# A change to a kernel

A Trainium2 kernel in raw Bass. Each change is traced through the code before it is run; then its result is given, and at the end why.

## The inputs

The reference program's inputs, by name, type and shape:

~~~text
x: float32 [2, 128, 256]
ctx_1024: float32 [2, 2048, 128]
mask_BxS2_bf1: bool [2, 2048]
L0_xattn_Wq: float32 [256, 2048]
L0_xattn_Wk: float32 [128, 1024]
L0_xattn_Wv: float32 [128, 1024]
L0_xattn_Wo: float32 [2048, 256]
L0_attn_w_q: float32 [256, 2048]
L0_attn_w_kv: float32 [256, 1024]
L0_attn_w_dense: float32 [2048, 256]
L0_ffn_gate_w: float32 [256, 16]
L0_ffn_expert_bias: float32 [16]
L0_ffn_shared_gate_w: float32 [256, 128]
L0_ffn_shared_up_w: float32 [256, 128]
L0_ffn_shared_down_w: float32 [128, 256]
L0_ffn_experts_gate_up: float32 [16, 256, 256]
L0_ffn_experts_down: float32 [16, 128, 256]
~~~

## The kernel

This version passes the check below. Parts that the changes do not touch are left out, as marked.

~~~python
from contextlib import ExitStack
import concourse.bass as bass
from concourse import mybir
ALU = mybir.AluOpType
ACT = mybir.ActivationFunctionType
AX = mybir.AxisListType
F32 = mybir.dt.float32
F32R = mybir.dt.float32r
U8 = mybir.dt.uint8
BF16 = mybir.dt.bfloat16
P = 128
NEG = -1e38
FAR = 3e38
EPS = 1e-5
def after(eng, sem, value):
    if not isinstance(value, int) or value > 0:
        eng.wait_ge(sem, value)
def later(g):
    return not isinstance(g, int) or g > 0
def perceiver_layer(nc, x, ctx_tokens, key_mask, xq_w, xk_w, xv_w, xo_w, sq_w, skv_w, sd_w,
                    gate_w, expert_bias, sh_gate_w, sh_up_w, sh_down_w, ex_gu_w, ex_down_w, out):
    B, T, H = x.shape
    _, KEYS, VIS = ctx_tokens.shape
    assert B == 2 and T == P and VIS == P and H == 2 * P
    HB = H // P
    XH = xq_w.shape[1] // P
    G = xk_w.shape[1] // P
    J = XH // G
    NBLK = KEYS // P
    CH = 512
    NCH = KEYS // CH
    SCALE = float(P) ** -0.5
    SH = sq_w.shape[1] // P
    R = skv_w.shape[1] // (2 * P)
    HR = SH // R
    E = gate_w.shape[1]
    F = ex_down_w.shape[1]
    RING = 4
    assert J == 2 and NCH == 4 and HR == 4 and F == P and E % RING == 0
    QD = 4
# ... lines 41 to 60 left out
    with ExitStack() as stack:
        def sb(name, shape, dt=F32):
            return stack.enter_context(nc.sbuf_tensor(name, shape, dt))
        def sem(name):
            return stack.enter_context(nc.semaphore(name))
        resid = sb("resid", [P, B, H])
        xn = sb("xn", [P, B, H])
        xnT_hi = sb("xnT_hi", [P, HB, B * T], F32R)
        xnT_lo = sb("xnT_lo", [P, HB, B * T], F32R)
# ... lines 70 to 90 left out
        wo = sb("wo", [P, J, H])
# ... lines 92 to 113 left out
        xnT = ones[:].rearrange("p (k t) -> p k t", k=HB)
# ... lines 115 to 118 left out
        wq2 = blocks0[:, 0:1024]
# ... lines 120 to 124 left out
        wq2_hi, wq2_lo = parts_hi[:, 0:1024], parts_lo[:, 0:1024]
        spare = pT[1].rearrange("p q j k t -> p (q j k t)")
        wq2_b_hi, wq2_b_lo = spare[:, 0:1024], spare[:, 1024:2048]
        wq2_of = ((wq2, wq2_hi, wq2_lo), (wq2_b, wq2_b_hi, wq2_b_lo))
        wk2_hi, wk2_lo = (v[:, 1024:1280].rearrange("p (k e) -> p k e", k=HB) for v in (parts_hi, parts_lo))
# ... lines 130 to 135 stand in the diff
        gu_hi, gu_lo = (
            v[:].rearrange("p b i d -> p (b i d)")[:, 0:RING * HB * 2 * F].rearrange("p (s n) -> p s n", s=RING)
            for v in (ctx_hi, ctx_lo))
# ... lines 139 to 143 left out
        q2T = work[:, 0:1024].rearrange("p (h t) -> p h t", h=HR)
        k2T = work[:, 1024:1280]
        v2 = work[:, 1280:1536].rearrange("p (b d) -> p b d", b=B)
        p2 = work[:, 1536:2560].rearrange("p (b h k) -> p b h k", b=B, h=HR)
# ... lines 148 to 157 left out
        pair = [stack.enter_context(nc.psum_tensor(f"pair{i}", [P, PAIR], F32)) for i in range(2)]
        rest_banks = [stack.enter_context(nc.psum_tensor(f"bank{i}", [P, CH], F32)) for i in range(4, 8)]
        bank = [pair[i // 2][:, i % 2 * CH:(i % 2 + 1) * CH] for i in range(4)] + [v[:] for v in rest_banks]
        X_BANK = bank[0:2]
        O_BANK = [bank[4][:, p * J * T:(p + 1) * J * T] for p in range(B)]
        O_FINAL = bank[3][:, 0:J * T]
        YO_BANK, WQK_BANK, Q_BANK = bank[5], bank[6], bank[7]
        D_LAST = (bank[7], bank[1])
        TURN2_LAST = (bank[0], bank[2])
        CTX_BANK = [bank[i] for i in (2, 3, 4, 5, 4, 5, 4, 5)]
        TURN_BANK = [bank[i] for i in (7, 6, 0, 1, 7, 6, 0, 1)]
        FIRST_BANK = [bank[i] for i in (7, 6, 4, 5, 7, 6, 5, 4)]
# ... lines 170 to 181 left out
        ld_ctx = [sem(f"ld_ctx{i}") for i in range(B * NCH)]
# ... lines 183 to 187 left out
        xnT_psum, xnT_hi_ready, xnT_ready = sem("xnT_psum"), sem("xnT_hi_ready"), sem("xnT_ready")
        xnT_whole = sem("xnT_whole")
# ... lines 190 to 203 left out
        av, final_av = sem("av"), sem("final_av")
# ... lines 205 to 211 left out
            sem("out_psum"), sem("added"))
        ld_wq2, ld_wkv2, ld_wd2 = [sem(f"ld_wq2_{i}") for i in range(2)], sem("ld_wkv2"), sem("ld_wd2")
        ld_wd2_last = sem("ld_wd2_last")
# ... lines 215 to 221 stand in the diff
        qa_ready, qb_ready, k2_ready, v2_ready = sem("qa_ready"), sem("qb_ready"), sem("k2_ready"), sem("v2_ready")
        s2_psum, s2_masked, s2_negmax, s2_exps, s2_rden, s2_probs = (
            sem("s2_psum"), sem("s2_masked"), sem("s2_negmax"), sem("s2_exps"), sem("s2_rden"), sem("s2_probs"))
# ... lines 225 to 242 left out
        def _(sp):
# ... lines 244 to 256 left out
            def load_o(g):
                after(sp, wo_ready, g)
                sp.dma_start(wv[:], xv_v[g]).then_inc(ld_wv, 16)
                sp.dma_start(wo[:], xo_v[g]).then_inc(ld_wo, 16)
# ... lines 261 to 281 left out
            def move_blocks(g, p):
                after(sp, av, 4 * (2 * g + p - 1))
# ... lines 284 to 296 left out
            for g in range(G - 3, G):
# ... lines 298 to 300 left out
                if g == G - 1:
                    load_o(g)
                move_blocks(g, 0)
# ... lines 304 to 320 stand in the diff
                    dst, done = wd2, ld_wd2
                sp.dma_start(dst.rearrange("p (h n) -> p h n", h=HR), sd_v[r]).then_inc(done, 16)
            sp.wait_ge(landed[1], 256 * (G - 1))
# ... lines 324 to 355 left out
        def _(pool):
# ... lines 357 to 371 left out
            def rest(dst, src, hi, ready):
                pool.tensor_tensor(dst, src, hi.bitcast(F32), ALU.subtract).then_inc(ready, 1)
# ... lines 374 to 381 left out
            def rest_p(u, p, c):
                pool.wait_ge(pT_hi_ready, 4 * (u - 1) + c + 1)
                part = chunk(p, c)
                rest(part, part.bitcast(F32), hi_slot(c), pT_lo_ready)
# ... lines 386 to 393 left out
            def ctx_rest(b):
                pool.wait_ge(ctx_hi_ready, NCH * (b + 1))
                rest(ctx_lo[:, b].rearrange("p i d -> p (i d)"), ctx_raw[:, b * KEYS:(b + 1) * KEYS],
                     ctx_hi[:, b].rearrange("p i d -> p (i d)"), ctx_lo_ready)
            def mask(b):
                pool.wait_ge(ld_mask[b], 16)
                for k in range(NCH):
                    pool.tensor_scalar(mask_bias[:, b, k * CH:(k + 1) * CH].rearrange("p (i q) -> p i q", q=P),
                                       mask8[:, b].rearrange("p (q i) -> p i q", i=NBLK)[:, 4 * k:4 * k + 4, :],
                                       -1.0, -NEG, ALU.add, ALU.mult).then_inc(mask_ready, 1)
# ... lines 404 to 409 stand in the diff
            rest_wq(2)
            ctx_rest(1)
# ... lines 412 to 417 left out
            for g in range(G - 2, G):
                beats(g, False)
# ... lines 420 to 430 stand in the diff
                rest(wd2_lo, wd2, wd2_hi, wd2_ready)
            def normalise(r):
                for b in range(B):
# ... lines 434 to 441 stand in the diff
            split_q(1)
            power(1, 1)
            split_k(1)
            normalise(0)
            split_q(2)
            split_k(2)
            def split_expert(i, s):
                pool.wait_ge(gu_hi_ready, RING * i + s + 1)
                rest(gu_lo[:, s], ring_gu[:, s].rearrange("p k f -> p (k f)"), gu_hi[:, s], gu_ready)
            for r in range(1, R - 2):
                normalise(r)
                split_q(r + 2)
                split_k(r + 2)
# ... lines 455 to 460 left out
            def split_down(first):
                pool.wait_ge(dn_hi_ready, RING)
                two = slice(first, first + 2)
                pool.tensor_tensor(dn_lo[:, two], ring_dn[:, two], dn_hi[:, two].bitcast(F32),
                                   ALU.subtract).then_inc(dn_ready, 2)
# ... lines 466 to 475 left out
        def _(pe):
# ... lines 477 to 480 left out
            def ctx_chunk(c):
                p, k = divmod(c, NCH)
                pe.wait_ge(ld_ctx[c], 16)
                if c >= 4:
                    pe.wait_ge(ctxT_lo_ready, c - 1)
                for i in range(4):
                    blk = p * NBLK + 4 * k + i
                    last = pe.transpose(CTX_BANK[c][:, i * P:(i + 1) * P], ctx_raw[:, blk * P:(blk + 1) * P], ident[:])
                last.then_inc(ctxT_psum, 1)
            def xn_transpose(b, n, dst):
                pe.wait_ge(xn_ready, B * n + (b if n else 1 - b) + 1)
                for k in range(HB):
                    last = pe.transpose(dst[:, k * P:(k + 1) * P], xn[:, b, k * P:(k + 1) * P], ident[:])
                last.then_inc(xnT_psum, 1)
            def wk_transpose(g):
                pe.wait_ge(ld_wk, 16 * (g + 1))
                after(pe, qk_lo_ready, 2 * g)
                pe.transpose(WQK_BANK[:, 0:P], wk[:], ident[:]).then_inc(wkT_psum if later(g) else wkT0_psum, 1)
            def q_project(g, j):
                if j == 0:
                    pe.wait_ge(wq_ready, g)
                for k in range(HB):
                    cols = slice(j * P, (j + 1) * P)
                    last = product(Q_BANK.rearrange("p (b j t) -> p j b t", b=B, j=J)[:, j],
# ... lines 505 to 507 left out
                if j == J - 1:
                    last.then_inc(q_psum, 1)
            def q_fold(g):
                pe.wait_ge(wkT_ready, g)
                pe.wait_ge(q_ready, g)
                product(WQK_BANK[:], (wkT_hi[:], wkT_lo[:]), (qT_hi[:], qT_lo[:]), True, True).then_inc(qk_psum, 1)
            def score(g, m):
                p, j, h = m // 4, m // 2 % 2, m % 2
                if m % 4 == 0:
                    pe.wait_ge(qk_hi_ready, 2 * g + p + 1)
                    pe.wait_ge(qk_lo_ready, 2 * g + p + 1)
                after(pe, masked, BEATS * g + m - 1)
                for i in range(2):
                    keys = slice((2 * h + i) * CH, (2 * h + i + 1) * CH)
                    dst = bank[2 * (m % 2) + i]
                    last = product(dst, (qk_hi[:, p, j], qk_lo[:, p, j]), (ctxT_hi[:, p, keys], ctxT_lo[:, p, keys]),
                                   True, True)
                last.then_inc(scores, 1)
            def attend(u, p, c):
                pe.wait_ge(pT_lo_ready, 4 * (u - 1) + c + 1)
                dst = O_BANK[p].rearrange("p (j q t) -> p j q t", j=J, q=QD)
                for i in range(4):
                    blk = 4 * c + i
                    last = product(dst, (ctx_hi[:, p, blk], ctx_lo[:, p, blk]),
                                   (hi_block(c, i), lo_block(p, blk)), blk == 0, blk == NBLK - 1)
                last.then_inc(av, 1)
            def attend_blocks(first, end):
                dst = O_BANK[0].rearrange("p (j q t) -> p j q t", j=J, q=QD)
                for blk in range(first, end):
# ... lines 537 to 541 left out
                    last = product(dst, (ctx_hi[:, 0, blk], ctx_lo[:, 0, blk]), (hi_block(c, i), lo_block(0, blk)),
# ... lines 543 to 545 left out
            def y_project(n, g):
                pe.wait_ge(wv_ready, g + 1)
                pe.wait_ge(oT_ready, n + 1)
                after(pe, added, 2 * n)
                product(YO_BANK[:, 0:J * T], (wv_hi[:], wv_lo[:]), (oT_hi[:], oT_lo[:]),
                        True, True).then_inc(y_psum, 1)
            def out_project(n, g):
                pe.wait_ge(wo_ready, g + 1)
                pe.wait_ge(yT_ready, n + 1)
                for j in range(J):
                    rows = slice(j * T, (j + 1) * T)
                    last = product(YO_BANK[:, j * H:(j + 1) * H], (yT_hi[:, rows], yT_lo[:, rows]),
                                   (wo_hi[:, j], wo_lo[:, j]), True, True)
                last.then_inc(out_psum, 1)
            def v_turn():
                pe.wait_ge(ld_wv, 16 * G)
                pe.wait_ge(masked, NB)
                pe.transpose(bank[2][:, 0:P], wv[:], ident[:]).then_inc(vo_psum, 1)
# ... lines 564 to 568 left out
            def vo_project(n):
# ... lines 570 to 572 left out
                for j in range(J):
                    rows = slice(j * T, (j + 1) * T)
                    last = product(YO_BANK[:, j * H:(j + 1) * H], (oT_hi[:, rows], oT_lo[:, rows]),
                                   (wq_hi[:, j], wq_lo[:, j]), True, True)
                last.then_inc(out_psum, 1)
# ... lines 578 to 607 left out
            def q0_project(b):
                pe.wait_ge(xnT_whole, 2 - b)
                for j in range(J):
                    for k in range(HB):
                        last = pe.matmul(Q_BANK[:, (b * J + j) * T:(b * J + j + 1) * T], wq[:, k, j * P:(j + 1) * P],
                                         xnT[:, k, b * T:(b + 1) * T], start=(k == 0), stop=(k == HB - 1))
                last.then_inc(q0_psum[b], 1)
            def q0_fold(b):
                pe.wait_ge(wkT0_ready, 1)
                pe.wait_ge(q0_ready[b], 1)
                cols = slice(b * J * T, (b + 1) * J * T)
                pe.matmul(WQK_BANK[:, cols], wkT0, q0[:, cols], start=True, stop=True
                          ).then_inc(qk_psum if b == 0 else qk0_psum, 1)
            def score_half(m, i):
                dst = bank[2 * (m % 2) + i]
# ... lines 623 to 625 left out
            def turn_first(f):
                j, c = f // 4, f % 4
                pe.wait_ge(exps, j + 1)
                if f == 1:
                    pe.wait_ge(qk_lo_ready, 2)
                if f in (2, 3):
                    pe.wait_ge(ctxT_lo_ready, NCH + f + 1)
                if f >= 4:
                    pe.wait_ge(first_ready, (1, 2, 4, 3)[f - 4])
                for i in range(4):
                    cols = slice((4 * c + i) * P, (4 * c + i + 1) * P)
                    last = pe.transpose(FIRST_BANK[f][:, i * P:(i + 1) * P], probs[:, j, cols], ident[:])
                last.then_inc(turned if c == 3 else first_psum, 1)
            def attend_first(first, end):
                pe.wait_ge(first_ready, 2 * J * 2)
                dst = O_BANK[0].rearrange("p (j t) -> p j t", j=J)
                for blk in range(first, end):
                    last = pe.matmul(dst, ctx_raw[:, blk * P:(blk + 1) * P], first_pT[:, :, blk, :],
                                     start=(blk == 0), stop=(blk == NBLK - 1))
                    if blk % 4 == 3:
                        last.then_inc(av, 1)
# ... lines 647 to 654 left out
            ctx_chunk(0)
            q0_fold(1)
            ctx_chunk(1)
# ... lines 658 to 661 left out
            score_half(0, 0)
            ctx_chunk(2)
            ctx_chunk(3)
# ... lines 665 to 686 stand in the diff
            turn_first(5)
            score(0, 6)
            turn_first(6)
            turn_first(7)
# ... lines 691 to 695 left out
            score(0, 7)
            q_fold(1)
            attend_first(0, 4)
            score(1, 0)
            score(1, 1)
            attend_first(4, 10)
            score(1, 2)
# ... lines 703 to 717 stand in the diff
            attend(1, 1, 1)
            with pe.Fori(2, G - 1) as g:
                for m in range(BEATS):
                    beat(g, m, True, True, True)
            def turn_final(f):
# ... lines 723 to 728 left out
                for i in range(4):
                    cols = slice((4 * c + i) * P, (4 * c + i + 1) * P)
                    last = pe.transpose(TURN_BANK[f][:, i * P:(i + 1) * P], probs[:, j, cols], ident[:])
                last.then_inc(final_psum, 1)
            def attend_final(c):
                pe.wait_ge(final_lo_ready, 4 + c + 1)
                dst = O_FINAL.rearrange("p (j t) -> p j t", j=J)
                for i in range(4):
                    blk = 4 * c + i
                    last = product(dst, (ctx_hi[:, 1, blk], ctx_lo[:, 1, blk]),
                                   (ctxT_hi[:, :, blk * P:(blk + 1) * P], ctxT_lo[:, :, blk * P:(blk + 1) * P]),
                                   blk == 0, blk == NBLK - 1)
                last.then_inc(final_av, 1)
            for m in range(BEATS - 1):
                beat(G - 1, m, False, True, True)
            score(G - 1, BEATS - 1)
# ... lines 745 to 747 left out
            out_project(LAST - 3, G - 2)
            attend(LAST - 2, 1, 2)
            QA, QB, KV, D_BANK = bank[0], bank[1], bank[2], bank[7]
            SC, PC = bank[3:5], bank[5:7]
            XT = [(xnT_hi[:, k, :], xnT_lo[:, k, :]) for k in range(HB)]
            def keep_warm(where, count):
                for _ in range(count):
                    pe.matmul(where, pT_hi[:, 0, 0:P], pT_hi[:, 0, 0:CH], start=True, stop=True)
            def query(r, head, cols, done):
                dst, h = (QA, QB)[head // 2], head % 2
                _, hi, lo = wq2_of[r % 2]
                for k in range(HB):
                    at = (k * HR + head) * P
                    last = product(dst[:, h * B * T + cols.start:h * B * T + cols.stop],
                                   (hi[:, at:at + P], lo[:, at:at + P]),
# ... lines 763 to 794 stand in the diff
                    if h == HR // 2:
                        pe.wait_ge(qb_ready if r or b else first_qb_ready, r + 1)
                    mm = pe.matmul(SC[b][:, h * P:(h + 1) * P], q2T[:, h, b * T:(b + 1) * T],
# ... lines 798 to 803 left out
            def dense2(r):
                pe.wait_ge(wd2_ready, r + 1)
                for b in range(B):
                    pe.wait_ge(c2_ready, 2 * r + b + 1)
                    for h in range(HR):
                        cols = slice(h * P, (h + 1) * P)
                        mm = product(D_BANK[:, b * H:(b + 1) * H], (c2_hi[:, b, cols], c2_lo[:, b, cols]),
                                     (wd2_hi[:, h * H:(h + 1) * H], wd2_lo[:, h * H:(h + 1) * H]),
                                     h == 0, h == HR - 1)
# ... lines 813 to 828 left out
            def turn2(r, b):
                pe.wait_ge(s2_probs, 2 * r + b + 1)
                dst = TURN2_LAST[b] if isinstance(r, int) and r == R - 1 else PC[b]
# ... lines 832 to 863 left out
            both, of = slice(0, B * T), [slice(b * T, (b + 1) * T) for b in range(B)]
# ... lines 865 to 869 left out
            y_project(LAST - 2, G - 2)
            vo_product()
            attend_final(1)
            out_project(LAST - 2, G - 2)
            attend_final(2)
            attend_final(3)
            attend_blocks(0, 3)
            vo_project(LAST - 1)
# ... lines 878 to 902 stand in the diff
            last_group2()
            keep_warm(QA, 5)
            xn_transpose(0, 2, bank[2])
            keep_warm(QA, 1)
            xn_transpose(1, 2, bank[5])
            keep_warm(QA, 2)
            def gate_up(i, s):
                m = RING * i + s
                pe.wait_ge(gu_ready, m + 1)
                after(pe, h_ready, m - 1)
                for half in range(2):
                    for k in range(HB):
                        at = (2 * k + half) * F
                        mm = product(GU[s % 2][:, half * B * T:(half + 1) * B * T],
                                     (gu_hi[:, s, at:at + F], gu_lo[:, s, at:at + F]), XT[k], k == 0, k == HB - 1)
                mm.then_inc(gu_psum, 1)
            def down(i, s):
# ... lines 920 to 922 left out
                after(pe, added3, B * (m - (RING if isinstance(m, int) else 2) + 1))
# ... lines 924 to 929 left out
            for b in range(B):
                pe.wait_ge(xnT_whole, 2 * B + b + 1)
# ... lines 932 to 935 left out
            pe.wait_ge(xnT_ready, 3 * B)
# ... lines 937 to 957 left out
        def _(act):
            act.preload_act_table(ACT.Exp)
            def ctx_chunk(c):
                b, k = divmod(c, NCH)
                act.wait_ge(ctxT_psum, c + 1)
                act.activation(ctxT_hi[:, b, k * CH:(k + 1) * CH], CTX_BANK[c][:], ACT.Copy).then_inc(ctxT_hi_ready, 1)
            def ctx_round(c):
                b, k = divmod(c, NCH)
                act.wait_ge(ld_ctx[c], 16)
                act.activation(ctx_hi[:, b, 4 * k:4 * k + 4].rearrange("p i d -> p (i d)"),
                               ctx_raw[:, c * CH:(c + 1) * CH], ACT.Copy).then_inc(ctx_hi_ready, 1)
            def xnT_copy(b, n, src):
                act.wait_ge(xnT_psum, B * n + b + 1)
                rows = src[:, 0:HB * P].rearrange("p (k t) -> p k t", k=HB)
                act.activation(xnT_hi[:, :, b * T:(b + 1) * T], rows, ACT.Copy).then_inc(xnT_hi_ready, 1)
                return rows
            def xnT_copy_whole(b, n, rows):
                act.wait_ge(xnT_ready, B * n + b + 1)
                act.activation(xnT[:, :, b * T:(b + 1) * T], rows, ACT.Copy).then_inc(xnT_whole, 1)
            def wkT_copy(g):
                act.wait_ge(wkT_psum, g)
                act.activation(wkT_hi[:], WQK_BANK[:, 0:P], ACT.Copy).then_inc(wkT_hi_ready, 1)
# ... lines 980 to 982 left out
            def fold_copy(g, p):
                if p == 0 and not later(g):
                    act.wait_ge(qk0_psum, 1)
                elif p == 0 or not later(g):
                    act.wait_ge(qk_psum, g + 1)
                if p == 1:
                    act.wait_ge(qk_lo_ready, 2 * g + 1)
                b = 1 - p
                after(act, scores, BEATS * (g - 1) + 4 * (p + 1))
                act.activation(qk_hi[:, p].rearrange("p j t -> p (j t)"), WQK_BANK[:, b * J * T:(b + 1) * J * T],
                               ACT.Copy).then_inc(qk_hi_ready, 1)
            def wq_round(g):
                after(act, q_psum, g - 1)
                act.wait_ge(ld_wq, 16 * (g + 1))
                act.activation(wq_hi[:], wq[:], ACT.Copy).then_inc(wq_hi_ready, 1)
            def o_round(g):
# ... lines 999 to 1002 left out
                act.activation(wo_hi[:], wo[:], ACT.Copy).then_inc(wo_hi_ready, 1)
# ... lines 1004 to 1008 left out
            def p_round(g, p, c):
                u = 2 * g + p
                if c == 0:
                    act.wait_ge(landed[p], 256 * (g + p))
                after(act, av, 4 * (u - 1) + c + 1 if not isinstance(u, int) or u else 0)
                act.activation(hi_slot(c), chunk(p, c).bitcast(F32), ACT.Copy).then_inc(pT_hi_ready, 1)
            def oT_copy(n, src, p, done, count):
                if isinstance(n, int):
                    act.wait_ge(some_key_ready, p + 1)
                act.wait_ge(done, count)
                act.activation(oT_hi[:], src, ACT.Copy, scale=some_key[:, p]).then_inc(oT_hi_ready, 1)
            def yT_copy(n):
                act.wait_ge(y_psum, n + 1)
                act.activation(yT_hi[:], YO_BANK[:, 0:J * T], ACT.Copy).then_inc(yT_hi_ready, 1)
# ... lines 1023 to 1059 left out
            def copy_first(f):
                j, c = f // 4, f % 4
                if c == 3:
                    act.wait_ge(turned, j + 1)
                else:
                    act.wait_ge(first_psum, 3 * j + c + 1)
                act.activation(first_pT[:, j, 4 * c:4 * c + 4].rearrange("p k t -> p (k t)"),
                               FIRST_BANK[f], ACT.Copy).then_inc(first_ready, 1)
            for b in (1, 0):
                act.wait_ge(xnT_psum, 2 - b)
                act.activation(xnT[:, :, b * T:(b + 1) * T],
                               X_BANK[b][:, 0:HB * P].rearrange("p (k t) -> p k t", k=HB),
                               ACT.Copy).then_inc(xnT_whole, 1)
            act.wait_ge(wkT0_psum, 1)
            act.activation(wkT0, WQK_BANK[:, 0:P], ACT.Copy).then_inc(wkT0_ready, 1)
            def q0_copy(b):
                act.wait_ge(q0_psum[b], 1)
                cols = slice(b * J * T, (b + 1) * J * T)
                act.activation(q0[:, cols], Q_BANK[:, cols], ACT.Copy).then_inc(q0_ready[b], 1)
            q0_copy(1)
            ctx_chunk(0)
            fold_copy(0, 0)
            ctx_chunk(1)
            q0_copy(0)
            act.wait_ge(xnT_whole, B)
            act.activation(xnT_hi[:].rearrange("p k t -> p (k t)"), xnT[:].rearrange("p k t -> p (k t)"),
                           ACT.Copy).then_inc(xnT_hi_ready, B)
# ... lines 1087 to 1107 stand in the diff
            q_copy(1)
            wkT_copy(1)
            wq_round(2)
            ctx_round(NCH)
            ctx_round(NCH + 1)
            fold_copy(1, 0)
            exp_row(0, 3)
            fold_copy(1, 1)
            ctx_round(NCH + 2)
            ctx_round(NCH + 3)
            o_round(0)
# ... lines 1119 to 1132 stand in the diff
            with act.Fori(2, G - 2) as g:
                group(g, True, True, True)
            group(G - 2, False, True, True)
            group(G - 1, False, False, True, last=True)
# ... lines 1137 to 1142 left out
            act.activation(wk[:], bank[2][:, 0:P], ACT.Copy).then_inc(vT_ready, 1)
            p_round(G - 1, 0, 0)
            oT_unit(LAST - 2, 1)
            p_round(G - 1, 0, 1)
            yT_copy(LAST - 2)
            act.wait_ge(vo_psum, 2)
# ... lines 1149 to 1160 stand in the diff
            act.wait_ge(ld_wq2[1], 16)
            act.activation(wq2_b_hi, wq2_b, ACT.Copy).then_inc(wq2_hi_ready, 1)
            QA, KV, PC = bank[0], bank[2], bank[5:7]
            def q_half(cols):
                return QA[:].rearrange("p (h t) -> p h t", h=2)[:, :, cols]
            def copy_q(r):
                after(act, s2_psum, 2 * r)
                act.wait_ge(qa_psum, r + 1)
                act.activation(q2T[:, 0:2].rearrange("p h t -> p (h t)"), QA[:], ACT.Copy).then_inc(qa_ready, 1)
            def copy_k(r):
                act.wait_ge(kv2_psum, r + 1)
                act.activation(k2T, KV[:, 0:B * T], ACT.Copy).then_inc(k2_ready, 1)
            def exps2(r, b):
                act.wait_ge(s2_negmax, 2 * r + b + 1)
                for h in range(HR):
                    act.activation(p2[:, b, h], p2[:, b, h], ACT.Exp, bias=nm2[:, b, h:h + 1],
                                   accum_out=ds2[:, b, h:h + 1]).then_inc(s2_exps, 1)
            def copy_c(r, b):
                after(act, c2_ready, 2 * (r - 1) + b + 1)
# ... lines 1180 to 1193 left out
            def group2(r, before, behind):
# ... lines 1195 to 1210 left out
                        act.activation(dn_hi[:, s], ring_dn[:, s], ACT.Copy).then_inc(dn_hi_ready, 1)
                if behind:
                    copy_k(r + 1)
# ... lines 1214 to 1228 stand in the diff
            act.wait_ge(kv2_psum, 1)
            act.activation(k2T[:, T:2 * T], KV[:, T:2 * T], ACT.Copy).then_inc(k2_ready, 1)
            group2(0, False, True)
# ... lines 1232 to 1234 left out
            def silu(m, s):
                after(act, h_ready, m - 1)
                act.wait_ge(gu_psum, m + 1)
                act.activation(sg[:, s % 2], GU[s % 2][:, 0:B * T], ACT.Silu).then_inc(silu_ready, 1)
            for b in range(B):
                act.wait_ge(xnT_psum, 2 * B + b + 1)
                rows = (bank[2], bank[5])[b][:, 0:HB * P].rearrange("p (k t) -> p k t", k=HB)
                act.activation(xnT[:, :, b * T:(b + 1) * T], rows, ACT.Copy).then_inc(xnT_whole, 1)
                act.activation(xnT_hi[:, :, b * T:(b + 1) * T], rows, ACT.Copy).then_inc(xnT_hi_ready, 1)
            act.wait_ge(logits, 1)
            act.activation(sc.rearrange("p b e -> p (b e)"), bank[6][:, 0:B * E], ACT.Exp,
# ... lines 1246 to 1275 left out
        def _(dve):
# ... lines 1277 to 1283 left out
            def norm_apply(b, n):
                dve.wait_ge(ln_pow, B * n + (b if n else 1 - b) + 1)
                after(dve, xnT_psum, B * (n - 1) + b + 1)
                dve.tensor_scalar(xn[:, b, :], resid[:, b, :], meanvar[:, b, 0:1], rstd[:, b],
                                  ALU.subtract, ALU.mult).then_inc(xn_ready, 1)
            def xnT_rest(b, n, src):
                dve.wait_ge(xnT_hi_ready, B * n + b + 1)
                dve.tensor_tensor(xnT_lo[:, :, b * T:(b + 1) * T], src[:, 0:HB * P].rearrange("p (k t) -> p k t", k=HB),
                                  xnT_hi[:, :, b * T:(b + 1) * T].bitcast(F32), ALU.subtract).then_inc(xnT_ready, 1)
            def ctx_chunk(c):
                b, k = divmod(c, NCH)
                dve.wait_ge(ctxT_hi_ready, c + 1)
                cols = slice(k * CH, (k + 1) * CH)
                dve.tensor_tensor(ctxT_lo[:, b, cols], CTX_BANK[c][:], ctxT_hi[:, b, cols].bitcast(F32),
                                  ALU.subtract).then_inc(ctxT_lo_ready, 1)
            def fold_rest(g, p):
                b = 1 - p
                dve.wait_ge(qk_hi_ready, 2 * g + p + 1)
                dve.tensor_tensor(qk_lo[:, p].rearrange("p j t -> p (j t)"), WQK_BANK[:, b * J * T:(b + 1) * J * T],
                                  qk_hi[:, p].bitcast(F32).rearrange("p j t -> p (j t)"),
                                  ALU.subtract).then_inc(qk_lo_ready, 1)
            def rest_of(lo, src, hi, hi_ready, count, ready):
                dve.wait_ge(hi_ready, count + 1)
                dve.tensor_tensor(lo[:], src[:, 0:lo.shape[1]], hi[:].bitcast(F32), ALU.subtract).then_inc(ready, 1)
            def wkT_rest(g):
                rest_of(wkT_lo, WQK_BANK, wkT_hi, wkT_hi_ready, g - 1, wkT_ready)
            def q_rest(g):
                rest_of(qT_lo, Q_BANK, qT_hi, q_hi_ready, g - 1, q_ready)
# ... lines 1312 to 1319 left out
            def mask_pair(g, m):
# ... lines 1321 to 1325 left out
                if not isinstance(g, int):
                    dve.wait_ge(mask_ready, B * NCH)
# ... lines 1328 to 1344 left out
            def oT_rest(n, src, p):
                dve.wait_ge(oT_hi_ready, n + 1)
                dve.scalar_tensor_tensor(oT_lo[:], src, some_key[:, p], oT_hi[:].bitcast(F32),
                                         ALU.mult, ALU.subtract).then_inc(oT_ready, 1)
# ... lines 1349 to 1391 left out
            def final_lo(f):
                dve.wait_ge(final_hi_ready, f + 1)
                dve.tensor_tensor(turned_block(f, 1), TURN_BANK[f], turned_block(f, 0).bitcast(F32),
                                  ALU.subtract).then_inc(final_lo_ready, 1)
            def odd_rest(c):
                dve.wait_ge(pT_hi_ready, 4 * (LAST - 2) + c + 1)
                part = chunk(0, c)
                dve.tensor_tensor(part, part.bitcast(F32), hi_slot(c).bitcast(F32),
                                  ALU.subtract).then_inc(odd_lo_ready, 1)
            QB, KV, D_BANK = bank[1], bank[2], bank[7]
            SC, PC = bank[3:5], bank[5:7]
            def first_qb(b, done, count, ready):
                cols = slice(b * T, (b + 1) * T)
                dve.wait_ge(done, count)
                dve.tensor_copy(q2T[:, 2:4, cols],
                                QB[:].rearrange("p (h t) -> p h t", h=2)[:, :, cols]).then_inc(ready, 1)
            def scale2(r, b):
                dve.wait_ge(s2_psum, 2 * r + b + 1)
                dve.scalar_tensor_tensor(p2[:, b], SC[b][:].rearrange("p (h k) -> p h k", h=HR), SCALE,
                                         causal[:].unsqueeze(1).broadcast_to([P, HR, P]),
                                         ALU.mult, ALU.add).then_inc(s2_masked, 1)
            def max2(r, b):
                dve.wait_ge(s2_masked, 2 * r + b + 1)
                dve.tensor_reduce(nm2[:, b], p2[:, b], AX.X, ALU.max, negate=True).then_inc(s2_negmax, 1)
            def round_to(hi, raw, ready):
# ... lines 1417 to 1423 stand in the diff
            def round_kv(r):
                after(dve, kv2_psum, r)
                dve.wait_ge(ld_wkv2, 32 * (r + 1))
                round_to(wk2_hi, wk2, wk2_hi_ready)
                dve.tensor_copy(wv2, wv2_raw).then_inc(wv2_ready, 1)
            def round_d(r):
                after(dve, d2_psum, r)
# ... lines 1431 to 1437 left out
            ctx_chunk(0)
            fold_rest(0, 0)
# ... lines 1440 to 1457 stand in the diff
            any_key(0)
            dve.wait_ge(mask_ready, NCH + 2)
            mask_pair(0, 4)
            dve.wait_ge(mask_ready, B * NCH)
# ... lines 1462 to 1464 left out
            q_rest(1)
            wkT_rest(1)
            mask_pair(0, 7)
            fold_rest(1, 0)
# ... lines 1469 to 1471 left out
            fold_rest(1, 1)
# ... lines 1473 to 1476 left out
            dve.wait_ge(ctxT_psum, B * NCH)
            dve.wait_ge(ctx_hi_ready, B * NCH)
            dve.wait_ge(ctx_lo_ready, B)
# ... lines 1480 to 1494 stand in the diff
            with dve.Fori(2, G - 1) as g:
                group(g, True, True)
            group(G - 1, False, True, last=True)
# ... lines 1498 to 1506 left out
            dve.tensor_tensor(wq_lo[:].rearrange("p k e -> p (k e)"), bank[2][:],
                              wq_hi[:].bitcast(F32).rearrange("p k e -> p (k e)"), ALU.subtract).then_inc(vo_ready, 1)
# ... lines 1509 to 1513 left out
            dve.wait_ge(added, 2 * (LAST - 1))
            add_out(LAST - 1, LAST, 1)
# ... lines 1516 to 1531 stand in the diff
                dve.tensor_copy(q2T[:, 2:4].rearrange("p h t -> p (h t)"), QB[:]).then_inc(qb_ready, 1)
            def copy_v(r):
                after(dve, c2_psum, 2 * r)
                dve.wait_ge(k2_ready, r + 1)
                dve.tensor_copy(v2.rearrange("p b d -> p (b d)"), KV[:, B * P:2 * B * P]).then_inc(v2_ready, 1)
            def rest_c(r):
                for b in range(B):
                    dve.wait_ge(c2_hi_ready, 2 * r + b + 1)
                    dve.tensor_tensor(c2_lo[:, b], PC[b][:], c2_hi[:, b].bitcast(F32),
                                      ALU.subtract).then_inc(c2_ready, 1)
            def invert(r, b):
                dve.wait_ge(s2_exps, HR * (2 * r + b + 1))
# ... lines 1544 to 1595 left out
            def xnT_rest_whole(b):
                dve.wait_ge(xnT_whole, B + b + 1)
                dve.wait_ge(xnT_hi_ready, 2 * B + b + 1)
                cols = slice(b * T, (b + 1) * T)
                dve.tensor_tensor(xnT_lo[:, :, cols], xnT[:, :, cols], xnT_hi[:, :, cols].bitcast(F32),
                                  ALU.subtract).then_inc(xnT_ready, 1)
# ... lines 1602 to 1620 left out
            def rest_h(m, s):
                dve.wait_ge(h_hi_ready, m + 1)
                dve.tensor_tensor(hT_lo[:, s], hT[:, s % 2], hT_hi[:, s].bitcast(F32),
                                  ALU.subtract).then_inc(h_lo_ready, 1)
# ... lines 1625 to 1711 left out
~~~

## The check

Each version is built for the chip and then run in the instruction-level simulator with its race detector on. The run must end, and the outputs must be finite and agree with the reference within bounds. A version can fail by a data race, a semaphore race, a deadlock, NaN or inf, wrong values, a read of memory that it has not written, or a refusal by the build. The simulator fills memory that was never written with NaN and refuses most reads of bytes that still belong to an earlier tile.

## Change 1, to the kernel above

~~~diff
--- before.py
+++ after.py
@@ -130,6 +130,7 @@
         wk2 = wkv2.rearrange("p (k s e) -> p k s e", k=HB, s=2)[:, :, 0, :]
         wv2_raw = wkv2.rearrange("p (k s e) -> p k s e", k=HB, s=2)[:, :, 1, :]
         wv2 = blocks0[:, 2560:2816].rearrange("p (k e) -> p k e", k=HB)
+        wk0 = wo[:].rearrange("p j n -> p (j n)")[:, 0:HB * P].rearrange("p (k e) -> p k e", k=HB)
         wd2_hi, wd2_lo = parts_hi[:, 1536:2560], parts_lo[:, 1536:2560]
         c2_hi = parts_hi[:, 2560:3584].rearrange("p (b n) -> p b n", b=B)
         c2_lo = parts_lo[:, 2560:3584].rearrange("p (b n) -> p b n", b=B)
@@ -215,7 +216,7 @@
         c2_whole_ready = [sem(f"c2_whole_ready{b}") for b in range(B)]
         wq2_hi_ready, wk2_hi_ready, wd2_hi_ready = sem("wq2_hi_ready"), sem("wk2_hi_ready"), sem("wd2_hi_ready")
         wq2_ready, wk2_ready, wd2_ready = sem("wq2_ready"), sem("wk2_ready"), sem("wd2_ready")
-        wv2_ready = sem("wv2_ready")
+        wv2_ready, wk0_ready = sem("wv2_ready"), sem("wk0_ready")
         qa_psum, qb_psum, kv2_psum = sem("qa_psum"), sem("qb_psum"), sem("kv2_psum")
         first_q, first_kv, first_qk_ready, first_qb_ready = (
             sem("first_q"), sem("first_kv"), sem("first_qk_ready"), sem("first_qb_ready"))
@@ -304,17 +305,23 @@
                 if g != G - 1:
                     load_o(g)
             def load_q(r):
-                after(sp, wq2_ready, r - 1)
+                if r == 2:
+                    sp.wait_ge(qb_psum, 1)
+                elif r > 2:
+                    sp.wait_ge(wq2_ready, r - 2)
                 sp.dma_start(wq2_of[r % 2][0].rearrange("p (k e) -> p k e", k=HB), sq_v[r]).then_inc(ld_wq2[r % 2], 16)
             def load_kv(r):
                 after(sp, wv2_ready, r)
-                after(sp, wk2_ready, r)
+                if r == 1:
+                    sp.wait_ge(wk0_ready, 1)
+                elif r > 1:
+                    sp.wait_ge(wk2_ready, r - 1)
                 for i in range(2):
                     sp.dma_start(wkv2.rearrange("p (k s e) -> p k s e", k=HB, s=2)[:, :, i, :],
                                  skv_v[r, i]).then_inc(ld_wkv2, 16)
             def load_d(r):
                 if isinstance(r, int) and r == R - 1:
-                    sp.wait_ge(wq2_ready, R - 1)
+                    sp.wait_ge(wq2_ready, R - 2)
                     dst, done = wq2, ld_wd2_last
                 else:
                     after(sp, wd2_ready, r)
@@ -404,6 +411,9 @@
             power(1, 0)
             power(0, 0)
             mask(0)
+            pool.wait_ge(xnT_hi_ready, B)
+            rest(xnT_lo[:].rearrange("p k t -> p (k t)"), xnT[:].rearrange("p k t -> p (k t)"),
+                 xnT_hi[:].rearrange("p k t -> p (k t)"), xnT_ready)
             rest_wq(1)
             mask(1)
             ctx_rest(0)
@@ -420,11 +430,11 @@
             for c in (0, 2):
                 rest_p(LAST - 1, 0, c)
             def split_q(r):
-                pool.wait_ge(wq2_hi_ready, r + 1)
+                pool.wait_ge(wq2_hi_ready, r)
                 raw, hi, lo = wq2_of[r % 2]
                 rest(lo, raw, hi, wq2_ready)
             def split_k(r):
-                pool.wait_ge(wk2_hi_ready, r + 1)
+                pool.wait_ge(wk2_hi_ready, r)
                 rest(wk2_lo, wk2, wk2_hi, wk2_ready)
             def split_d(r):
                 pool.wait_ge(wd2_hi_ready, r + 1)
@@ -434,8 +444,6 @@
                     pool.wait_ge(s2_rden, 2 * r + b + 1)
                     pool.tensor_tensor(p2[:, b], p2[:, b], rd2[:, b].unsqueeze(2).broadcast_to([P, HR, P]),
                                        ALU.mult).then_inc(s2_probs, 1)
-            split_q(0)
-            split_k(0)
             power(0, 1)
             pool.wait_ge(xn_ready, B + 1)
             split_d(0)
@@ -665,22 +673,20 @@
             pe.wait_ge(ctxT_lo_ready, 2)
             score_half(0, 1).then_inc(scores, 1)
             q0_fold(0)
+            ctx_chunk(NCH)
             pe.wait_ge(ctxT_lo_ready, 3)
             score_half(1, 0)
             pe.wait_ge(ctxT_lo_ready, NCH)
             score_half(1, 1).then_inc(scores, 1)
-            ctx_chunk(NCH)
+            ctx_chunk(NCH + 1)
             score(0, 2)
-            ctx_chunk(NCH + 1)
             score(0, 3)
             ctx_chunk(NCH + 2)
-            turn_first(0)
-            turn_first(1)
-            ctx_chunk(2 * NCH - 1)
+            ctx_chunk(NCH + 3)
             pe.wait_ge(ctxT_lo_ready, NCH + 2)
             score(0, 4)
-            turn_first(2)
-            turn_first(3)
+            for f in range(4):
+                turn_first(f)
             pe.wait_ge(ctxT_lo_ready, 2 * NCH)
             score(0, 5)
             turn_first(4)
@@ -703,15 +709,15 @@
             attend_first(10, 12)
             score(1, 3)
             attend_first(12, 16)
+            score(1, 4)
+            y_project(0, 0)
+            score(1, 5)
             q_project(2, 0)
             q_project(2, 1)
             wk_transpose(2)
-            score(1, 4)
-            y_project(0, 0)
+            score(1, 6)
+            out_project(0, 0)
             q_fold(2)
-            score(1, 5)
-            out_project(0, 0)
-            score(1, 6)
             score(1, 7)
             pe.wait_ge(ctx_lo_ready, B)
             attend(1, 1, 0)
@@ -763,32 +769,40 @@
                                    [v[:, cols] for v in XT[k]], k == 0, k == HB - 1)
                 if h == 1:
                     last.then_inc(done, 1)
-            def first_query(head, cols):
-                dst, (_, hi, lo) = QA[:, cols], wq2_of[0]
-                at = [slice((k * HR + head) * P, (k * HR + head + 1) * P) for k in range(HB)]
+            def query0(head, b, done):
+                dst, h = (QA, QB)[head // 2], head % 2
                 for k in range(HB):
-                    pe.matmul(dst, lo[:, at[k]], xnT_hi[:, k, cols], start=(k == 0), stop=False)
-                    pe.matmul(dst, hi[:, at[k]], xnT_hi[:, k, cols], start=False, stop=False)
+                    at = (k * HR + head) * P
+                    last = pe.matmul(dst[:, (h * B + b) * T:(h * B + b + 1) * T], wq2[:, at:at + P],
+                                     xnT[:, k, b * T:(b + 1) * T], start=(k == 0), stop=(k == HB - 1))
+                if h == 1:
+                    last.then_inc(done, 1)
+            def values2(b):
+                for k in range(HB):
+                    last = pe.matmul(KV[:, (B + b) * P:(B + b + 1) * P], xnT[:, k, b * T:(b + 1) * T],
+                                     wv2[:, k], start=(k == 0), stop=(k == HB - 1))
+                return last
+            def keys_values0(b, done):
+                pe.wait_ge(wk0_ready, 1)
+                pe.wait_ge(wv2_ready, 1)
+                for k in range(HB):
+                    pe.matmul(KV[:, b * P:(b + 1) * P], wk0[:, k], xnT[:, k, b * T:(b + 1) * T],
+                              start=(k == 0), stop=(k == HB - 1))
+                values2(b).then_inc(done, 1)
+            def queries2(r, cols):
+                pe.wait_ge(wq2_ready, r)
                 pe.wait_ge(xnT_ready, 2 * B)
-                for k in range(HB):
-                    pe.matmul(dst, hi[:, at[k]], xnT_lo[:, k, cols], start=False, stop=(k == HB - 1))
-            def queries2(r, cols):
-                pe.wait_ge(wq2_ready, r + 1)
                 for head in range(HR):
                     query(r, head, cols, (qa_psum, qb_psum)[head // 2])
             def keys_values2(r, cols, done):
-                pe.wait_ge(wk2_ready, r + 1)
+                pe.wait_ge(wk2_ready, r)
                 pe.wait_ge(wv2_ready, r + 1)
                 after(pe, v2_ready, r)
                 for k in range(HB):
                     product(KV[:, cols], (wk2_hi[:, k], wk2_lo[:, k]), [v[:, cols] for v in XT[k]],
                             k == 0, k == HB - 1)
-                if isinstance(r, int) and r == 0:
-                    pe.wait_ge(xnT_whole, B + cols.stop // T)
                 for b in range(cols.start // T, cols.stop // T):
-                    for k in range(HB):
-                        last = pe.matmul(KV[:, (B + b) * P:(B + b + 1) * P], xnT[:, k, b * T:(b + 1) * T],
-                                         wv2[:, k], start=(k == 0), stop=(k == HB - 1))
+                    last = values2(b)
                 last.then_inc(done, 1)
             def scores2(r, b):
                 for h in range(HR):
@@ -878,25 +892,24 @@
             attend_blocks(3, 12)
             xn_transpose(0, 1, WQK_BANK)
             attend_blocks(12, NBLK)
-            pe.wait_ge(xnT_ready, B + 1)
-            pe.wait_ge(wq2_ready, 1)
-            query(0, 0, of[0], first_q)
-            query(0, 1, of[0], first_q)
+            pe.wait_ge(ld_wq2[0], 16)
+            pe.wait_ge(xnT_whole, B + 1)
+            for head in range(3):
+                query0(head, 0, first_q)
             vo_project(LAST)
-            query(0, 2, of[0], first_q)
-            query(0, 3, of[0], first_q)
-            keys_values2(0, of[0], first_kv)
+            query0(3, 0, first_q)
+            keys_values0(0, first_kv)
             pe.wait_ge(first_qk_ready, 2)
             scores2(0, 0)
-            keep_warm(bank[4], 2)
+            keep_warm(bank[4], 3)
             xn_transpose(1, 1, WQK_BANK)
             keep_warm(bank[4], 2)
-            pe.wait_ge(xnT_hi_ready, 2 * B)
-            first_query(0, of[1])
-            query(0, 1, of[1], qa_psum)
-            keys_values2(0, of[1], kv2_psum)
-            query(0, 2, of[1], qb_psum)
-            query(0, 3, of[1], qb_psum)
+            pe.wait_ge(xnT_whole, B + 2)
+            query0(0, 1, qa_psum)
+            query0(1, 1, qa_psum)
+            keys_values0(1, kv2_psum)
+            query0(2, 1, qb_psum)
+            query0(3, 1, qb_psum)
             group2(0, False)
             for r in range(1, R - 1):
                 group2(r, True)
@@ -1087,21 +1100,21 @@
             ctx_chunk(2)
             ctx_chunk(3)
             ctx_round(0)
+            ctx_chunk(4)
             fold_copy(0, 1)
             ctx_round(1)
-            ctx_chunk(4)
-            ctx_round(2)
-            ctx_round(3)
             ctx_chunk(5)
             wq_round(1)
             exp_row(0, 0)
             ctx_chunk(6)
-            copy_first(0)
             ctx_chunk(7)
-            copy_first(1)
             exp_row(0, 1)
-            for f in range(2, 6):
+            for f in range(4):
                 copy_first(f)
+            ctx_round(2)
+            copy_first(4)
+            copy_first(5)
+            ctx_round(3)
             exp_row(0, 2)
             copy_first(6)
             copy_first(7)
@@ -1119,14 +1132,14 @@
             exp_row(1, 0)
             exp_row(1, 1)
             oT_unit(0, 0)
+            wq_round(3)
+            yT_copy(0)
+            p_round(0, 1, 0)
             q_copy(2)
             wkT_copy(2)
-            wq_round(3)
-            p_round(0, 1, 0)
-            yT_copy(0)
-            fold_copy(2, 0)
             p_round(0, 1, 1)
             exp_row(1, 2)
+            fold_copy(2, 0)
             p_round(0, 1, 2)
             p_round(0, 1, 3)
             exp_row(1, 3)
@@ -1149,12 +1162,9 @@
             act.activation(wq_hi[:].rearrange("p k e -> p (k e)"), bank[2][:], ACT.Copy).then_inc(vo_hi_ready, 1)
             p_round(G - 1, 0, 2)
             p_round(G - 1, 0, 3)
-            act.wait_ge(ld_wq2[0], 16)
-            act.wait_ge(final_av, 2)
-            act.activation(wq2_hi, wq2, ACT.Copy).then_inc(wq2_hi_ready, 1)
             oT_copy(LAST - 1, O_FINAL, 1, final_av, 4)
             act.wait_ge(ld_wkv2, 32)
-            act.activation(wk2_hi, wk2, ACT.Copy).then_inc(wk2_hi_ready, 1)
+            act.activation(wk0, wk2, ACT.Copy).then_inc(wk0_ready, 1)
             act.activation(wv2, wv2_raw, ACT.Copy).then_inc(wv2_ready, 1)
             act.wait_ge(ld_wd2, 16)
             act.activation(wd2_hi, wd2, ACT.Copy).then_inc(wd2_hi_ready, 1)
@@ -1214,15 +1224,21 @@
                 for b in range(B):
                     act.wait_ge(p2T_psum, 2 * r + b + 1)
                     act.activation(p2T[:, b], PC[b][:], ACT.Copy).then_inc(p2T_ready, 1)
-            xnT_rows = xnT_copy(0, 1, WQK_BANK)
+            def whole_rows(b):
+                act.wait_ge(xnT_psum, B + b + 1)
+                act.activation(xnT[:, :, b * T:(b + 1) * T],
+                               WQK_BANK[:, 0:HB * P].rearrange("p (k t) -> p k t", k=HB),
+                               ACT.Copy).then_inc(xnT_whole, 1)
+            whole_rows(0)
             oT_unit(LAST - 1, 0)
-            xnT_copy_whole(0, 1, xnT_rows)
             act.wait_ge(first_q, 1)
             act.activation(q2T[:, 0:2, 0:T], q_half(slice(0, T)), ACT.Copy).then_inc(first_qk_ready, 1)
             act.wait_ge(first_kv, 1)
             act.activation(k2T[:, 0:T], KV[:, 0:T], ACT.Copy).then_inc(first_qk_ready, 1)
-            xnT_rows = xnT_copy(1, 1, WQK_BANK)
-            xnT_copy_whole(1, 1, xnT_rows)
+            whole_rows(1)
+            act.wait_ge(xnT_whole, B + 2)
+            act.activation(xnT_hi[:].rearrange("p k t -> p (k t)"), xnT[:].rearrange("p k t -> p (k t)"),
+                           ACT.Copy).then_inc(xnT_hi_ready, B)
             act.wait_ge(qa_psum, 1)
             act.activation(q2T[:, 0:2, T:2 * T], q_half(slice(T, 2 * T)), ACT.Copy).then_inc(qa_ready, 1)
             exps2(0, 0)
@@ -1417,7 +1433,7 @@
                 dve.tensor_copy(hi, raw).then_inc(ready, 1)
             def round_q(r):
                 after(dve, qb_psum, r - 1)
-                dve.wait_ge(wq2_hi_ready, r)
+                dve.wait_ge(wq2_hi_ready, r - 1)
                 dve.wait_ge(ld_wq2[r % 2], 16 * (r // 2 + 1))
                 raw, hi, _ = wq2_of[r % 2]
                 round_to(hi, raw, wq2_hi_ready)
@@ -1440,18 +1456,14 @@
             ctx_chunk(1)
             ctx_chunk(2)
             ctx_chunk(3)
-            dve.wait_ge(xnT_hi_ready, B)
-            dve.tensor_tensor(xnT_lo[:].rearrange("p k t -> p (k t)"), xnT[:].rearrange("p k t -> p (k t)"),
-                              xnT_hi[:].bitcast(F32).rearrange("p k t -> p (k t)"),
-                              ALU.subtract).then_inc(xnT_ready, B)
             dve.wait_ge(mask_ready, 2)
             mask_pair(0, 0)
-            fold_rest(0, 1)
             ctx_chunk(4)
             dve.wait_ge(mask_ready, NCH)
             mask_pair(0, 1)
+            ctx_chunk(5)
             mask_pair(0, 2)
-            ctx_chunk(5)
+            fold_rest(0, 1)
             mask_pair(0, 3)
             ctx_chunk(6)
             ctx_chunk(7)
@@ -1480,15 +1492,15 @@
             dve.wait_ge(av, 4)
             turn(1, 0)
             oT_rest(0, O_BANK[0], 0)
-            q_rest(2)
-            wkT_rest(2)
             turn(1, 1)
             mask_pair(1, 4)
             yT_rest(0)
-            fold_rest(2, 0)
             denominators(1, 1)
             mask_pair(1, 5)
+            q_rest(2)
+            wkT_rest(2)
             mask_pair(1, 6)
+            fold_rest(2, 0)
             mask_pair(1, 7)
             turn(1, 2)
             turn(1, 3)
@@ -1516,16 +1528,18 @@
             dve.wait_ge(added, 2 * LAST)
             norm_stats(0, 1)
             norm_apply(0, 1)
-            xnT_rest(0, 1, WQK_BANK)
             oT_rest(LAST, O_BANK[0], 0)
             add_out(LAST, LAST - 1, 0)
             dve.wait_ge(added, 2 * (LAST + 1))
             norm_stats(1, 1)
             first_qb(0, first_q, 2, first_qb_ready)
             norm_apply(1, 1)
-            xnT_rest(1, 1, WQK_BANK)
             scale2(0, 0)
             max2(0, 0)
+            dve.wait_ge(xnT_hi_ready, 2 * B)
+            dve.tensor_tensor(xnT_lo[:].rearrange("p k t -> p (k t)"), xnT[:].rearrange("p k t -> p (k t)"),
+                              xnT_hi[:].bitcast(F32).rearrange("p k t -> p (k t)"),
+                              ALU.subtract).then_inc(xnT_ready, B)
             def copy_qb(r):
                 after(dve, s2_psum, 2 * r)
                 dve.wait_ge(qb_psum, r + 1)
~~~

### Trace

1. The diff in order.
 - Views: `wk0` is a 256-column view of `wo`. New semaphore `wk0_ready`.
 - SP: `load_q`, `load_kv` and `load_d` thresholds move down by one round; `load_q(2)` waits on `qb_psum`, `load_kv(1)` on `wk0_ready`.
 - Pool: a new `rest(xnT_lo, xnT, xnT_hi, xnT_ready)` after `mask(0)`; `split_q`/`split_k` wait for r; `split_q(0)` and `split_k(0)` go.
 - PE start: `ctx_chunk(4)`, `ctx_chunk(5)` and `ctx_chunk(7)` earlier, `turn_first(0)` and `turn_first(1)` later. PE g=1: `y_project(0, 0)`, `score(1, 5)`, `q_project(2, ...)` reordered.
 - PE group 0: `query0`, `values2`, `keys_values0` read raw `wq2`, `wk0`, `wv2` and `xnT`. `queries2` waits `wq2_ready` r and `xnT_ready` 2*B.
 - ACT: reordered start and beats; `wk0` is written in place of `wk2_hi`; `whole_rows`; one copy into `xnT_hi` with +B.
 - DVE: the first `xnT_lo` subtract (+B) goes; both `xnT_rest(b, 1, ...)` go; one whole subtract with +B comes after `max2(0, 0)`; orders change.

2. Round-0 weights on `wq2`. `load_q(0)` fills `wq2`; PE now waits `ld_wq2[0]` 16 itself. PE issues `query0` heads 0, 1, 2, then 3 for b=0, with `first_q` incremented at heads 1 and 3, total 2. DVE's `first_qb(0, first_q, 2, ...)` matches. For b=1, head 1 increments `qa_psum` and head 3 `qb_psum`. `load_q(2)` overwrites `wq2` after `qb_psum` 1, which is the last reader. MATMULs complete in program order by the Trainium skill's tensor engine page, so the b=0 reads are covered too.

3. Counts on `wq2_hi_ready`. The removed ACT copy took one increment away. The remaining ACT copy `wq2_b_hi` gives 1 for r=1; `split_q(1)` waits 1 and leaves `wq2_ready` 1; `queries2(1)` waits 1. `round_q(2)` waits r-1 = 1, then gives 2; `split_q(2)` waits 2. `load_q(3)` waits `wq2_ready` 1, the split of r=1, which read `wq2_b`. `load_d(R-1)` waits R-2, the split of round R-2. Consistent.

4. Counts on k. `load_kv(1)` waits `wv2_ready` 1 and `wk0_ready` 1, both after ACT read the raw halves. `round_kv(1)` gives `wk2_hi_ready` 1, `split_k(1)` waits 1, `keys_values2(1)` waits `wk2_ready` 1, `load_kv(2)` waits 1. Consistent.

5. `wk0` lies over `wo`. Could Pool or ACT still need `wo`? ACT's own `wo` copy precedes on its queue, and the write follows `oT_copy(LAST - 1, O_FINAL, 1, final_av, 4)`. The last Pool reader and its link to PE's `vo_product()` are in omitted lines, so this is not settled here. No failing schedule is visible in what is printed.

6. Start-up reorder: can it cycle? PE `ctx_chunk(4)` needs `ctxT_lo_ready` 3, which DVE gives before any mask. `ctx_chunk(5)` needs 4, also given. `score(0, 2)` needs `masked` 1 and `score(0, 3)` needs 2; DVE does `mask_pair(0, 0)`, chunk 4, `mask_pair(0, 1)`, whose inputs are the two half-score pairs. ACT issues `ctx_chunk(4)` before `fold_copy(0, 1)`, so DVE's chunk 4 is fed. `ctx_chunk(6)` needs 5 and chunk 7 needs 6; DVE supplies both before blocking on later scores. `turn_first(2)` needs `ctxT_lo_ready` 7, met after `mask_pair(0, 3)`, whose score precedes it on PE. No cycle.

7. The new Pool instruction. `xnT`, `xnT_hi` and `xnT_lo` are SBUF, so GpSimd may read and write them. It waits `xnT_hi_ready` B, which ACT gives in one step after writing `xnT_hi`. `xnT` is complete by ACT's own `wait_ge(xnT_whole, B)`. Data is sound. What does it add to `xnT_ready`? The helper reads `pool.tensor_tensor(dst, src, hi.bitcast(F32), ALU.subtract).then_inc(ready, 1)`. The removed DVE instruction had `.then_inc(xnT_ready, B)`, with B = 2. The contribution of norm 0 has gone from 2 to 1.

8. Is the old base of 2 confirmed? Before: 2 from that subtract, then `xnT_rest(0, 1, ...)` and `xnT_rest(1, 1, ...)` one each, total 4. `xnT_copy_whole(0, 1, ...)` waited B*1+0+1 = 3 and `xnT_copy_whole(1, 1, ...)` waited 4; PE waited B+1 = 3. The third norm adds one each through `xnT_rest_whole`, total 6, matching `pe.wait_ge(xnT_ready, 3 * B)`. Every threshold fits that sum with no hidden increment needed.

9. Now: Pool 1, then DVE after `max2(0, 0)` +B = 2, total 3. Who waits above that? `queries2(r, cols)` has `pe.wait_ge(xnT_ready, 2 * B)`, that is 4, and it serves the rounds r >= 1. Could the missing unit come from `xnT_rest_whole(0)`? That needs `xnT_whole` 3 and `xnT_hi_ready` 5. The latter comes from ACT after `xnT_psum` 5, which PE gives in `xn_transpose(0, 2, bank[2])`, after `last_group2()` on the same in-order queue. PE is parked at the wait for 4 before it can issue that transpose. The wait is never met.

10. Is there an earlier stop? PE reads `xnT_lo` in `q_project(1, ...)`. No wait on `xnT_ready` is printed ahead of it; if an omitted line asks for B = 2, PE stops already there, since the next increment (DVE's) lies behind PE's own later work. Either place gives the same kind of failure.

11. The g=1 reorder: PE `y_project(0, 0)` waits on `oT_ready` 1 after `score(1, 4)`; ACT places `yT_copy(0)` after `wq_round(3)`, whose wait `q_psum` 2 is already met by `q_project(2, ...)`'s count only if that has been issued.

12. Correction to step 11: `wq_round(3)` waits `after(act, q_psum, 2)`. If `q0_project` uses its own `q0_psum`, `q_psum` is 1 after `q_project(1)` and 2 after `q_project(2)`. PE then needs only `y_project(0, 0)` and `score(1, 5)` before `q_project(2)`. `y_project` needs `oT_ready` from `oT_unit(0, 0)`, ahead of `wq_round(3)` on ACT. `score(1, 5)` needs `masked` through `mask_pair(1, 4)`, ahead of `yT_rest(0)` on DVE. That ordering drains.

13. Weighing. The certain fault is the `xnT_ready` total of 3 against a wait for 4, on every schedule; the `wk0` overlay is only unsettled. The forecast is that PE hangs, at `queries2` at the latest, and the other engines then stop behind it.

Verdict before the run: it deadlocks (chance of passing: 3 in 100).

### Result

The version deadlocked.

~~~text
DeadlockException: Deadlock detected!
simulate(): machine quiescent with 65 timeline(s) still parked — deadlock:
  core 0 I-1744: parked on SemWait { wait: SyncWait { sync_type: semaphore, id: 124, ant_name: Some("xnT_ready"), wait_mode: sem_ge_imm, wait_value: Some(4), wait_reg: None }, receive_overhead_ns: 29 }
  core 0 I-1761: parked on Device
~~~

## Trying a fix

Steps 7 to 9 found this fault: the parked `xnT_ready` wait for 4 is the one in `queries2`, and the helper's single increment leaves 3. The Pool subtract has to give `B`, as the removed subtract did; lowering the wait would leave `3 * B` unreachable.

~~~diff
--- before.py
+++ after.py
@@ -413,6 +413,7 @@
             mask(0)
             pool.wait_ge(xnT_hi_ready, B)
-            rest(xnT_lo[:].rearrange("p k t -> p (k t)"), xnT[:].rearrange("p k t -> p (k t)"),
-                 xnT_hi[:].rearrange("p k t -> p (k t)"), xnT_ready)
+            pool.tensor_tensor(xnT_lo[:].rearrange("p k t -> p (k t)"), xnT[:].rearrange("p k t -> p (k t)"),
+                               xnT_hi[:].rearrange("p k t -> p (k t)").bitcast(F32),
+                               ALU.subtract).then_inc(xnT_ready, B)
             rest_wq(1)
             mask(1)
~~~

Pool now gives 2 and the second norm's DVE subtract 2, so `queries2` gets its 4; the third norm brings 6 for `3 * B`. Operands stay the same, and `split_down` already uses a Pool increment of 2. The remaining risk lies behind the old stop: later group-2 rounds with the lowered counts, and omitted lines, have not yet run. The printed counts there agree, so a pass is likely. Chance of passing: 88 in 100.

The patched version passed the check.

The run confirms that the sum of `xnT_ready` now reaches both `queries2` and the third norm's wait; the patched version was not run on a chip. The patch cures the fault by restoring the missing increment. It adds no wait, keeps the subtract on Pool and gives up no part of the change. The run tested all hunks together, so it proves none of the reorderings alone. The printed code shows no second place to mend.

## Why change 1 failed

A wait for at least a count can be met only by increments that do not themselves lie behind that wait. The rule follows from the code's counts and PE's program order, and the Trainium skill's page on debugging hangs lists an unsatisfiable semaphore wait as a usual cause. Before the change the removed subtract credited both halves at once. On a chip PE would wait for ever too (chip not run).

The trace in hindsight. The forecast was right, and steps 7 to 9 decided it.

Step 12 is false in "`score(1, 5)` needs `masked` through `mask_pair(1, 4)`". The wait is BEATS * 1 + 5 - 1 = 12 with BEATS = 8, which `mask_pair(1, 3)` meets at one increment per pair, the count step 6 used. Step 12 also names the wrong giver of `oT_ready`: the printed increment is in DVE's `oT_rest`, which waits for ACT's `oT_hi_ready`. `oT_rest(0, O_BANK[0], 0)` stands ahead of `mask_pair(1, 4)` on DVE, so the order still drains.

Step 10's earlier stop rested on a supposed guard in left-out lines; the parked wait for 4, which PE reaches only behind `q_project(1, ...)`, rules it out. Step 5 rested on left-out readers of `wo`, and step 12 assumed that `q_psum` has no hidden increments. The patched version keeps the `wk0` overlay and the reorder, so the check found no fault in either.

To carry over. When an instruction moves to another engine through a helper, compare the helper's semaphore increment with the one removed, then re-add the running total against each later wait on that semaphore, including those many phases on.
